# A change to a kernel

A Trainium2 kernel in raw Bass. Each change is traced through the code before it is run; then its result is given, and at the end why.

## The inputs

From the reference program:

~~~python
kernel_name = 'mk_xattn_seq_d1_seqx_r8_9db978'
~~~

The reference program's inputs, by name, type and shape:

~~~text
x: float32 [8, 56, 256]
ctx_2048: float32 [8, 1500, 256]
L0_xattn_ln1_scale: float32 [256]
L0_xattn_ln1_offset: float32 [256]
L0_xattn_wq1: float32 [256, 2048]
L0_xattn_bq1: float32 [2048]
L0_xattn_wk1: float32 [256, 2048]
L0_xattn_bk1: float32 [2048]
L0_xattn_wv1: float32 [256, 2048]
L0_xattn_bv1: float32 [2048]
L0_xattn_wo1: float32 [2048, 256]
L0_xattn_bo1: float32 [256]
L0_xattn_bias_k1: float32 [1, 1, 16, 128]
L0_xattn_bias_v1: float32 [1, 1, 16, 128]
L0_xattn_ln2_scale: float32 [256]
L0_xattn_ln2_offset: float32 [256]
L0_xattn_wq2: float32 [256, 2048]
L0_xattn_bq2: float32 [2048]
L0_xattn_wk2: float32 [256, 2048]
L0_xattn_bk2: float32 [2048]
L0_xattn_wv2: float32 [256, 2048]
L0_xattn_bv2: float32 [2048]
L0_xattn_wo2: float32 [2048, 256]
L0_xattn_bo2: float32 [256]
L0_xattn_bias_k2: float32 [1, 1, 16, 128]
L0_xattn_bias_v2: float32 [1, 1, 16, 128]
L0_xattn_ln_mlp_scale: float32 [256]
L0_xattn_ln_mlp_offset: float32 [256]
L0_xattn_w_fc1: float32 [256, 1024]
L0_xattn_b_fc1: float32 [1024]
L0_xattn_w_fc2: float32 [1024, 256]
L0_xattn_b_fc2: float32 [256]
~~~

## The kernel

This version passes the check below. Parts that the changes do not touch are left out, as marked.

~~~python
import concourse.bass as bass
from concourse import mybir
from contextlib import ExitStack
F32 = mybir.dt.float32
F32R = mybir.dt.float32r
ALU = mybir.AluOpType
ACT = mybir.ActivationFunctionType
X = mybir.AxisListType.X
ds = bass.ds
LAYERS, B, Q, D, H, K, T, F = 2, 8, 56, 256, 16, 128, 1500, 1024
P = 128
DC = D // P
ROWS = B * Q
RG = 4
RGP = ROWS // RG
FLAT = Q * H
TILES = FLAT // P
TQ = P // H
NT = B * TILES
CT = 125
XT = CT + 1
NCT = T // CT
PIECES = 4
PCT = NCT // PIECES
PT_COLS = T // PIECES
KEPT = (B - 1) * PIECES
BANK = 512
HALVES = 2
GT = (4, 3)
GROUPS = B * HALVES
STEPS = HALVES * NCT
LAYER_STEPS = B * STEPS
SUB_LAG, PV_LAG = 14, 17
RING = 4
NAT_STEPS = (9, 13, 17, 21)
TR_STEPS = (18, 22, 26, 30)
SPLIT_NEXT, SPLIT_SECOND = (12, 15), (0, 4)
QUARTER, QUARTERS = 32, 4
MOVES = QUARTERS * QUARTERS
TURNED = GROUPS - 1
TURN_STEP = 7
NAT_W = 2 * D + 2
FT = F // P
QUADS = H // 4
JOBS = 2 * H
SCALE = float(K) ** -0.5
LN_EPS = 1e-5
HI, LO = 0, 1
TERMS = ((HI, HI), (HI, LO), (LO, HI))
COL_LN = 0
COL_BQ = COL_LN + 3 * 2 * DC
COL_BV = COL_BQ + LAYERS * H
COL_B1 = COL_BV + LAYERS * H
N_COLS = COL_B1 + FT
INIT = 4
LN_CHAIN = 4
EXTRA = 80
LAST_HEAD = (H - 1) * TQ
def build(nc, x_rows, ctx_nat, ctx_tr, weights, cols, out_bias, head_rows, value_rows,
          ident_in, mask_in, pick_in, dk_rows, lb_flat, out):
    stack = ExitStack()
    with stack:
        place_at = [(nc.sbuf_base + 63) // 64 * 64]
        def sb(name, shape, dtype):
            size = 4
            for n in shape[1:]:
                size *= n
            at = place_at[0]
            place_at[0] += (size + 31) // 32 * 32
            return nc.alloc_sbuf_tensor_at(name, shape, dtype, offset=at)
        def sem(name):
            return stack.enter_context(nc.semaphore(name))
# ... lines 73 to 76 left out
        xres = sb("xres", [RGP, RG, D], F32)
        ident = sb("ident", [P, P], F32)
# ... lines 79 to 103 left out
        N_TR, N_NAT = DC * 2 * T, NCT * NAT_W
# ... lines 105 to 128 left out
        cs = [sb(f"cs{u}", [P, 2, ROWS], F32R) for u in range(4)]
# ... lines 130 to 142 left out
        ht32 = sb("ht32", [P, DC, ROWS], F32)
# ... lines 144 to 152 left out
        psum = stack.enter_context(nc.psum_tensor("psum", [P, 8 * BANK], F32))
        bank = [psum[:, i * BANK:(i + 1) * BANK] for i in range(8)]
        S_BANK = [bank[0], bank[1]]
        O_BANK = [bank[2 + j] for j in range(GT[0])]
        O_LAST = [bank[j] for j in range(GT[1])]
        NB_BANK, MT_BANK, OT_BANK = bank[6], bank[7], bank[7]
        OT_LAST = bank[1]
        PICK_BANK, LB_BANK, IDLE_BANK = bank[2], bank[4], bank[1]
        LN_BANK = [bank[7], bank[2]]
        Q_BANK = [bank[0], bank[1], bank[3], bank[4]]
        QP_BANK = [[bank[5], bank[6]], [bank[7], bank[2]]]
        C_BANK = [bank[0], bank[1], bank[7], bank[2]]
        Y_BANK = [bank[3], bank[4], bank[6], bank[5]]
        zeroed, filled = sem("zeroed"), sem("filled")
        x_in = [sem(f"x_in{g}") for g in range(RG)]
        tables_in, consts_in, bo_in = sem("tables_in"), sem("consts_in"), sem("bo_in")
        setup_step = sem("setup_step")
        cq_step, cq_ready, dv_ready = sem("cq_step"), sem("cq_ready"), sem("dv_ready")
        nat_in, tr_in = sem("nat_in"), sem("tr_in")
        nat_hi, nat_lo, tr_hi, tr_lo = sem("nat_hi"), sem("nat_lo"), sem("tr_hi"), sem("tr_lo")
        w_in = [sem(f"w_in{u}") for u in range(4)]
        w_hi, w_lo, w_used = sem("w_hi"), sem("w_lo"), sem("w_used")
# ... lines 175 to 178 left out
        ln_stats, ln_aggr, ln_chain, ln_pow = sem("ln_stats"), sem("ln_aggr"), sem("ln_chain"), sem("ln_pow")
        xn_ready, xt_mm = sem("xn_ready"), sem("xt_mm")
        h32_ready, h_hi, h_lo = sem("h32_ready"), sem("h_hi"), sem("h_lo")
        q_mm, q_hi, q_lo = sem("q_mm"), sem("q_hi"), sem("q_lo")
        qp_mm, qp_out = sem("qp_mm"), sem("qp_out")
        lb_mm, lb_rows_ready, lb_written = sem("lb_mm"), sem("lb_rows_ready"), sem("lb_written")
# ... lines 185 to 187 left out
        first_qs_hi, first_qs_lo = sem("first_qs_hi"), sem("first_qs_lo")
        most_qs_hi = sem("most_qs_hi")
        s_mm, copied, max_done = sem("s_mm"), sem("copied"), sem("max_done")
        mt_mm, max_ready, nb_mm = sem("mt_mm"), sem("max_ready"), sem("nb_mm")
        sub_done, exp_done, pt_lo, pv_mm = sem("sub_done"), sem("exp_done"), sem("pt_lo"), sem("pv_mm")
        rden_ready, pn_ready = sem("rden_ready"), sem("pn_ready")
        on_act, on_dve = sem("on_act"), sem("on_dve")
        ot_mm, ot_out, ot_last = sem("ot_mm"), sem("ot_out"), sem("ot_last")
        turned, moved = sem("turned"), sem("moved")
        pn_picked = sem("pn_picked")
        dv80_step, p80_hi, p80_lo = sem("dv80_step"), sem("p80_hi"), sem("p80_lo")
        pm_ready, oth_early, oth_hi, oth_lo = sem("pm_ready"), sem("oth_early"), sem("oth_hi"), sem("oth_lo")
        c_mm, c_hi, c_lo, g32_ready = sem("c_mm"), sem("c_hi"), sem("c_lo"), sem("g32_ready")
        y_mm, xb_ready, saved, x_ready = sem("y_mm"), sem("xb_ready"), sem("saved"), sem("x_ready")
        out_written = sem("out_written")
        settled = sem("settled")
        N_TABLES, N_CONSTS = 2, 2
        def settle(eng):
            eng.sem_inc(settled, 1)
        started_by = {
            "pe": [w_used, xt_mm, q_mm, qp_mm, lb_mm, s_mm, mt_mm, nb_mm, pv_mm, ot_mm, pn_picked, c_mm, y_mm],
            "act": [saved, w_hi, h_hi, q_hi, qp_out, most_qs_hi, first_qs_hi, copied, exp_done, on_act, ot_out,
                    p80_hi, oth_early, oth_hi, c_hi, g32_ready],
            "dve": [filled, x_ready, ln_stats, ln_aggr, ln_chain, xn_ready, h32_ready, h_lo, dk_ready, cq_step, cq_ready,
                    dv_ready, gp_ready, gp_used, q_lo, first_qs_lo, lb_rows_ready, nat_hi, tr_hi, max_done,
                    max_ready, sub_done, rden_ready, pn_ready, on_dve, ot_last, turned, moved, p80_lo,
                    oth_lo, c_lo, xb_ready],
            "pool": [zeroed, setup_step, nat_lo, tr_lo, w_lo, ln_pow, qs_hi, qs_lo, pt_lo, dv80_step, pm_ready],
        }
        def start(eng, name):
            for counter in started_by[name]:
                eng.sem_inc(counter, INIT)
        qt_tiles = qt[:].rearrange("p n c r -> p c n r")
        def head_rows_of(h):
            return qt[:].rearrange("p n c (h e) -> p c n h e", h=H, e=TQ)[:, :, :, ds(h, 1)].rearrange(
                "p c n a e -> p c n (a e)")
        def of_tiles(ap):
            return ap.rearrange("p (n r) -> p n r", r=P)
        def by_tile(ap):
            return ap.rearrange("p c (n e) -> p c n e", e=TQ)
        def ctx_tr_chunk(half, part, c):
            at = (half * 2 + part) * T + c * CT
            return ctx[:, at:at + CT]
        def keys_of(c):
            return XT if c == 0 else CT
        def ctx_nat_hi(c):
            at = N_TR + c * NAT_W
            return ctx[0:keys_of(c), at:at + D + 2]
        def ctx_nat_lo(c):
            at = N_TR + c * NAT_W + D + 2
            return ctx[0:keys_of(c), at:at + D]
        def as_f32(ap):
            return ap.bitcast(F32)
        def piece_views(p):
            nat = ctx[0:CT, ds(p * (PCT * NAT_W) + N_TR, PCT * NAT_W)].rearrange("p (t d) -> p t d", t=PCT)
            tr = ctx[:, 0:N_TR].rearrange("p (c h t) -> p c h t", c=DC, h=2)[:, :, :, ds(p * PT_COLS, PT_COLS)]
            return nat[:, :, 0:D], nat[:, :, D + 2:NAT_W], tr[:, :, HI], tr[:, :, LO]
        def slot(h, c):
            return slots[h][0:CT, c, :]
        def logits(h, c):
            return slots[h][0:keys_of(c), c, :]
        def split_weights(h, part, c):
            return pt[0:keys_of(c), part, c % RING, 0:GT[h] * P]
        def scores(h, k):
            return S_BANK[k % 2][0:CT, 0:GT[h] * P]
        def shift(h, c):
            return NB_BANK[0:keys_of(c), 0:GT[h] * P]
        def most_heads(ap):
            return ap.rearrange("p (n r) -> p n r", r=P)[:, :, 0:LAST_HEAD]
        def last_head(ap):
            return ap.rearrange("p c (n r) -> p c n r", r=P)[:, :, :, LAST_HEAD:P]
        def lagging(k, lag):
            i = k - lag
            h, c = divmod(i % STEPS, NCT)
            return i, h, c
        def batch_at(l, b):
            return b if l == 0 else b * -1 + (B - 1)
        def tiles_of(batch, h):
            return ds(batch * TILES + h * GT[0], GT[h])
        block = stack.enter_context(nc.Block())
        @block.sync
        def _(sp):
            def load_weight(job, u, products):
                sp.wait_ge(w_lo, INIT + job - 3)
                settle(sp)
                if products is not None:
                    sp.wait_ge(gp_ready, INIT + products)
                    settle(sp)
                sp.dma_start(w_raw[u][:], weights[ds(job, 1)].rearrange("a p n -> (a p) n")).then_inc(w_in[u], 16)
            def load_bias(m):
                sp.wait_ge(xb_ready, INIT + m * RG)
                sp.dma_start(bo[:], out_bias[m:m + 1, :].rearrange("a n -> (a n)").partition_broadcast(RGP)).then_inc(
                    bo_in, 16)
            def load_dk_first(m):
                sp.wait_ge(gp_used, INIT + m * H)
                sp.dma_start(dk_first[:], dk_rows[m:m + 1, 0:4 * K].rearrange(
                    "a n -> (a n)").partition_broadcast(P)).then_inc(dk_first_in, 16)
            def load_nat(batch, n, p):
                sp.wait_ge(nat_lo, INIT + n)
                settle(sp)
                sp.dma_start(nat_stage[:], ctx_nat[ds(batch, 1), ds(p, 1)].rearrange(
                    "a b t c d -> (a b t) c d")).then_inc(nat_in, 16)
            def load_tr(batch, n, p):
                sp.wait_ge(tr_lo, INIT + n)
                settle(sp)
                sp.dma_start(tr_stage[:], ctx_tr[ds(batch, 1), ds(p, 1)].rearrange(
                    "a b p c t -> (a b p) c t")).then_inc(tr_in, 16)
            for g in range(2):
                sp.dma_start(xres[:, g], x_rows[:, g]).then_inc(x_in[g], 16)
            sp.dma_start(hrow[:], head_rows).then_inc(hrow_in, 16)
            sp.dma_start(ident[:], ident_in).then_inc(tables_in, 16)
            sp.dma_start(col[:], cols).then_inc(tables_in, 16)
            sp.wait_ge(dk_ready, INIT + 1)
# ... lines 301 to 325 left out
                def extra_row(b, h):
                    return lb_flat[l:l + 1, ds(batch_at(l, b) * FLAT + h * GT[0] * P, GT[h] * P)]
                def load_extra(b, h, first):
                    if not first:
                        sp.wait_ge(mt_mm, INIT + l * GROUPS + b * 2 + (h - 1))
                        settle(sp)
                    sp.dma_start(t_max[h][CT:XT, :], extra_row(b, h)).then_inc(max_row_in[h], 16)
                    if not first:
                        sp.wait_ge(pt_lo, INIT + l * LAYER_STEPS + b * STEPS + (h * NCT - STEPS + 1))
                        settle(sp)
                    sp.dma_start(slots[h][CT:XT, 0, :], extra_row(b, h)).then_inc(slot_row_in[h], 16)
# ... lines 337 to 406 left out
            def weight_lo(job, u):
                pool.wait_ge(w_hi, INIT + job + 1)
                settle(pool)
                nc.gpsimd.tensor_tensor(w[u][:, LO, :], w_raw[u][:], as_f32(w[u][:, HI, :]),
                                        ALU.subtract).then_inc(w_lo, 1)
            def nat_part_lo(n, p):
                _, lo_part, _, _ = piece_views(p)
                hi_part = piece_views(p)[0]
                pool.wait_ge(nat_hi, INIT + n + 1)
                settle(pool)
                nc.gpsimd.tensor_tensor(lo_part, nat_stage[:], as_f32(hi_part), ALU.subtract).then_inc(nat_lo, 1)
            def tr_part_lo(n, p):
                hi_part, lo_part = piece_views(p)[2:]
                pool.wait_ge(tr_hi, INIT + n + 1)
                settle(pool)
                nc.gpsimd.tensor_tensor(lo_part, tr_stage[:], as_f32(hi_part), ALU.subtract).then_inc(tr_lo, 1)
            def split_q(b, h, half, n):
                src = qt_tiles[:, half, ds(b * TILES + h * GT[0], GT[h])]
                nc.gpsimd.tensor_copy(of_tiles(qs[h][:, HI, half]), src).then_inc(qs_hi, 1)
                pool.wait_ge(qs_hi, INIT + n + 1)
                settle(pool)
                nc.gpsimd.tensor_tensor(of_tiles(qs[h][:, LO, half]), src, of_tiles(as_f32(qs[h][:, HI, half])),
                                        ALU.subtract).then_inc(qs_lo, 1)
            def norm(m):
                pool.wait_ge(ln_chain, INIT + m * LN_CHAIN + 1)
                settle(pool)
                nc.gpsimd.tensor_tensor(ln_y[:], ln_v[:], minus_half[:], ALU.pow).then_inc(ln_pow, 1)
# ... lines 434 to 466 left out
                def weights_lo(b, i, h, c):
                    pool.wait_ge(exp_done, INIT + l * LAYER_STEPS + b * STEPS + (i + 1))
                    settle(pool)
                    nc.gpsimd.tensor_tensor(split_weights(h, LO, c), logits(h, c),
                                            as_f32(split_weights(h, HI, c)), ALU.subtract).then_inc(pt_lo, 1)
# ... lines 472 to 519 left out
                def mask_extra(h, s, free):
                    pool.wait_ge(c_mm, INIT + free)
                    settle(pool)
                    nc.gpsimd.tensor_tensor(pm[s][:], as_f32(p80[:]), mask[:, ds(h, 1)].to_broadcast([EXTRA, ROWS]),
                                            ALU.mult).then_inc(pm_ready, 1)
# ... lines 525 to 544 left out
        def _(pe):
            mm = nc.tensor.matmul
            def keep_busy(n):
                for _ in range(n):
                    mm(IDLE_BANK[:, 0:P], filler[:], filler[:], start=True, stop=True)
            def norm_transposes(m):
                for g in range(RG):
                    pe.wait_ge(xn_ready, INIT + m * RG + g + 1)
                    settle(pe)
                    for c in range(DC):
                        last = nc.tensor.transpose(LN_BANK[c][:, g * RGP:(g + 1) * RGP],
                                                   xn[:, g, c * P:(c + 1) * P], ident[0:RGP, 0:RGP])
                        if g == RG - 1:
                            last.then_inc(xt_mm, 1)
            def first_queries(m, n, job):
                def term(u, a, part, c):
                    return mm(Q_BANK[u][:, 0:ROWS], w[u][:, a, c * P:(c + 1) * P], ht[:, part, c, :],
                              start=(a, part, c) == (HI, HI, 0), stop=(part, c) == (LO, DC - 1))
                pe.wait_ge(w_hi, INIT + job + 2)
                for c in range(DC):
                    pe.wait_ge(h_hi, INIT + m * DC + c + 1)
                    for u in range(2):
                        term(u, HI, HI, c)
# ... lines 568 to 570 left out
                        term(u, LO, HI, c)
                for c in range(DC):
                    pe.wait_ge(h_lo, INIT + m * DC + c + 1)
                    for u in range(2):
                        last = term(u, HI, LO, c)
                        if c == DC - 1:
                            last.then_inc(q_mm, 1)
            def residual(m):
                pe.wait_ge(xb_ready, INIT + m * RG + RG)
                for g in range(RG):
                    mm(Y_BANK[g][0:RGP, 0:D], ident[0:RGP, 0:RGP], xres[:, g, :], start=True, stop=False)
            def project(out_bank, u, moving, ready, more):
                for m, terms in ((HI, (HI, LO)), (LO, (HI,))):
                    counter, value, step = ready[m]
                    for c in range(DC):
                        if c == 0 or step:
                            pe.wait_ge(counter, value + c * step)
                        for a in terms:
                            last = mm(out_bank, w[u][:, a, c * P:(c + 1) * P], moving(m, c),
                                      start=(m, c, a) == (HI, 0, HI), stop=(not more and (m, c) == (LO, DC - 1)))
                return last
            def h_ready(m):
                return (h_hi, INIT + m * DC + 1, 1), (h_lo, INIT + m * DC + 1, 1)
            def queries(u, n, job):
                pe.wait_ge(w_lo, INIT + job + 1)
                pe.wait_ge(q_lo, INIT + n - 3)
                project(Q_BANK[u][:, 0:ROWS], u, lambda m, c: ht[:, m, c, :], h_ready(l), False).then_inc(q_mm, 1)
            def carried_queries(u, n):
                bank_of = QP_BANK[u % 2]
                pe.wait_ge(qp_out, INIT + 2 * (n - 1))
                pe.wait_ge(q_lo, INIT + n + 1)
                for c in range(DC):
                    for a, m in TERMS:
                        last = mm(bank_of[c][:, 0:ROWS], w[u][:, a, D + c * P:D + (c + 1) * P], qh[u][:, m, :],
                                  start=(a, m) == (HI, HI), stop=(a, m) == (LO, HI))
                    last.then_inc(qp_mm if c == 0 else w_used, 1)
            def score_chunk(h, c, k, first_of=None):
                R = GT[h] * P
                terms = [(half, a, m) for half in range(DC) for a, m in TERMS]
                if first_of is not None:
                    terms = [(half, a, m) for m in (HI, LO) for half in range(DC) for a in (HI, LO)[:2 - m]]
                for half, a, m in terms:
                    if first_of is not None and (half, a) == (0, HI):
                        pe.wait_ge(first_qs_lo if m else first_qs_hi, INIT + first_of + 1)
                    last = mm(scores(h, k), ctx_tr_chunk(half, a, c), qs[h][:, m, half, 0:R],
                              start=(half, a, m) == terms[0], stop=(half, a, m) == terms[-1])
                last.then_inc(s_mm, 1)
            def max_transposes(h):
                for j in range(GT[h]):
                    last = nc.tensor.transpose(MT_BANK[:, j * XT:(j + 1) * XT], t_max[h][:, j * P:(j + 1) * P],
                                               ident[0:XT, 0:XT])
                last.then_inc(mt_mm, 1)
            def spread_max(h):
                for j in range(GT[h]):
                    last = nc.tensor.transpose(NB_BANK[0:XT, j * P:(j + 1) * P],
                                               mx_group[:, j:j + 1].to_broadcast([P, XT]), ident[:])
                last.then_inc(nb_mm, 1)
            def weighted_context(h, c, j, out_bank):
                hi, lo = (split_weights(h, a, c)[:, j * P:(j + 1) * P] for a in (HI, LO))
                mm(out_bank[:, 0:D + 2], hi, ctx_nat_hi(c), start=(c == 0), stop=False, skip_group_check=True)
                mm(out_bank[:, 0:D], hi, ctx_nat_lo(c), start=False, stop=False, skip_group_check=True)
                return mm(out_bank[:, 0:D + 2], lo, ctx_nat_hi(c), start=False, stop=(c == NCT - 1),
                          skip_group_check=True)
            def context_transposes(j0, j1, out_bank):
                n = j1 - j0
                for half in range(DC):
                    for j in range(j0, j1):
                        at = (half * n + (j - j0)) * P
                        last = nc.tensor.transpose(out_bank[:, at:at + P], on[:, j, half * P:(half + 1) * P], ident[:])
                last.then_inc(ot_mm, 1)
            def head_context(u, n, job, extra):
                s = u % 2
                pe.wait_ge(w_lo, INIT + job + 1)
                pe.wait_ge(c_lo, INIT + n - 3)
                if extra:
                    project(C_BANK[u][:, 0:ROWS], u, lambda m, c: oth[s][:, m, c, :],
                            ((oth_hi, INIT + n + 1, 0), (oth_lo, INIT + n + 1, 0)), True)
                    pe.wait_ge(pm_ready, INIT + n + 1)
                    mm(C_BANK[u][:, 0:ROWS], dv80[:], pm[s][:], start=False, stop=True).then_inc(c_mm, 1)
                else:
                    project(C_BANK[u][:, 0:ROWS], u, lambda m, c: ht[:, m, c, :], h_ready(LAYERS),
                            False).then_inc(c_mm, 1)
            def first_contexts(n, job):
                for u in range(2):
                    pe.wait_ge(w_lo, INIT + job + u + 1)
                    pe.wait_ge(c_lo, INIT + n + u - 3)
                    project(C_BANK[u][:, 0:ROWS], u, lambda m, c, u=u: oth[u][:, m, c, :],
                            ((oth_hi, INIT + n + u + 1, 0), (oth_lo, INIT + n + u + 1, 0)), True)
                for u in range(2):
                    pe.wait_ge(pm_ready, INIT + n + u + 1)
                    mm(C_BANK[u][:, 0:ROWS], dv80[:], pm[u][:], start=False, stop=True).then_inc(c_mm, 1)
            def row_group(u, g, first, last_head):
                rows = slice(g * RGP, (g + 1) * RGP)
                for a, m in TERMS:
                    last = mm(Y_BANK[g][0:RGP, 0:D], cs[u][:, a, rows], w[u][:, m, D:2 * D],
                              start=first and (a, m) == (HI, HI), stop=last_head and (a, m) == (LO, HI))
                return last
            def output_rows(u, n, first):
                pe.wait_ge(c_lo, INIT + n + 1)
                for g in range(RG):
                    last = row_group(u, g, first, False)
                last.then_inc(w_used, 1)
            def last_output_rows(n):
                pe.wait_ge(c_lo, INIT + n + 1)
                for g in range(2):
                    row_group(2, g, False, False)
                pe.wait_ge(c_lo, INIT + n + 2)
                for g in range(2):
                    row_group(3, g, False, True).then_inc(y_mm, 1)
                for g in range(2, RG):
                    row_group(2, g, False, False)
                    last = row_group(3, g, False, True)
                    if g == 2:
                        last.then_inc(y_mm, 1)
                last.then_inc(w_used, 2)
            def output_quad(n, job, extra, first, last_quad):
                for u in range(4):
                    if extra and first and u == 0:
                        output_rows(0, n, False)
                        head_context(2, n + 2, job + 2, True)
                    elif not (last_quad and u >= 2):
                        head_context((u + 2) % 4, n + (u + 2), job + (u + 2), extra)
                        output_rows(u, n + u, first and u == 0)
                if last_quad:
                    last_output_rows(n + 2)
            start(pe, "pe")
            pe.wait_ge(filled, INIT + 1)
            keep_busy(12)
            pe.wait_ge(tables_in, 16 * N_TABLES)
            norm_transposes(0)
            keep_busy(4)
            for l in range(LAYERS):
                def extra_logits():
                    pe.wait_ge(gp_used, INIT + (l + 1) * H)
                    settle(pe)
                    pe.wait_ge(q_lo, INIT + (l + 1) * H)
                    for c in range(DC):
                        last = mm(LB_BANK[0:H, 0:ROWS], g_cols[:, c, :], ht32[:, c, :],
                                  start=(c == 0), stop=(c == DC - 1))
                    last.then_inc(lb_mm, 1)
                def query_quad(quad, first_quad, last_quad):
                    for u in range(4):
                        ahead = u + 2 if first_quad and u == 0 else u + 1
                        if not (last_quad and u == 3) and not (first_quad and u == 1):
                            queries(ahead % 4, l * H + quad * 4 + ahead, l * JOBS + quad * 4 + ahead)
                        carried_queries(u, l * H + quad * 4 + u)
                first_queries(l, l * H, l * JOBS)
                pe.wait_ge(saved, INIT + l * RG)
                query_quad(0, True, False)
                with pe.Fori(1, QUADS - 1) as quad:
# ... lines 721 to 739 left out
                def batch_steps(b, first, tail):
                    for k in range(PV_LAG if tail else STEPS):
# ... lines 742 to 759 left out
                        if c == 1 and (h == 1 or not first) and k < NCT + (0 if tail else 2):
                            pe.wait_ge(max_ready, INIT + group)
                            pe.wait_ge(sub_done, INIT + (group - 1) * NCT)
                            spread_max(1 - h)
                batch_steps(0, True, False)
                with pe.Fori(1, B) as b:
                    batch_steps(b, False, False)
                batch_steps(B, False, True)
                pe.wait_ge(on_act, INIT + (l + 1) * (2 * GROUPS) - 2)
                pe.wait_ge(on_dve, INIT + (l + 1) * (3 * B) - 1)
                residual(l)
                pe.wait_ge(on_act, INIT + (l + 1) * (2 * GROUPS) - 1)
                pe.wait_ge(on_dve, INIT + (l + 1) * (3 * B))
                context_transposes(0, 2, OT_BANK)
                pe.wait_ge(on_act, INIT + (l + 1) * (2 * GROUPS))
                context_transposes(2, GT[1], OT_LAST)
                pe.wait_ge(consts_in, 16 * N_CONSTS)
                pe.wait_ge(pn_ready, INIT + (l + 1) * GROUPS)
                settle(pe)
                for j in range(TQ):
                    last = mm(PICK_BANK[0:EXTRA, j * NT:(j + 1) * NT], pick[:, j, :], pn_extra[:],
                              start=(j == 0), stop=True, skip_group_check=True)
                last.then_inc(pn_picked, 1)
                heads, jobs = l * H, l * JOBS + H
                first_contexts(heads, jobs)
                output_quad(heads, jobs, True, True, False)
                with pe.Fori(1, QUADS - 1) as quad:
                    output_quad(heads + quad * 4, jobs + quad * 4, True, False, False)
                output_quad(heads + 4 * (QUADS - 1), jobs + 4 * (QUADS - 1), True, False, True)
                keep_busy(15)
                norm_transposes(l + 1)
                keep_busy(4)
            for u in range(2):
                head_context(u, LAYERS * H + u, LAYERS * JOBS + u, False)
            output_quad(LAYERS * H, LAYERS * JOBS, False, True, False)
            output_quad(LAYERS * H + 4, LAYERS * JOBS + 4, False, False, True)
        @block.scalar
        def _(act):
            go = nc.scalar.activation
            def weight_hi(job, u, n_raw):
                act.wait_ge(w_in[u], n_raw * 16 + 16)
                act.wait_ge(w_used, INIT + job - 3)
                go(w[u][:, HI, :], w_raw[u][:], ACT.Copy).then_inc(w_hi, 1)
            def norm(m):
                at = m * (2 * DC) + COL_LN
                act.wait_ge(xt_mm, INIT + m * DC + DC)
                go(ht[:, HI, 0, :], LN_BANK[0][:, 0:ROWS], ACT.Identity, bias=col[:, ds(at + DC, 1)],
                   scale=col[:, ds(at, 1)]).then_inc(h_hi, 1)
                act.wait_ge(h32_ready, INIT + m * DC + 1)
                go(ht[:, HI, 1, :], ht32[:, 1, :], ACT.Copy).then_inc(h_hi, 1)
            for g in range(2, RG):
                act.dma_start(xres[:, g], x_rows[:, g]).then_inc(x_in[g], 16)
            for u in range(2):
                act.dma_start(w_raw[u][:], weights[u]).then_inc(w_in[u], 16)
# ... lines 814 to 816 left out
            for u in range(4):
                act.wait_ge(w_in[u], 16)
                go(w[u][:, HI, :], w_raw[u][:], ACT.Copy).then_inc(w_hi, 1)
                if u == 1:
                    act.wait_ge(tables_in, 16 * N_TABLES)
                    norm(0)
            for l in range(LAYERS):
                first_at = batch_at(l, 0) * TILES
                def query_hi(u, h):
                    act.wait_ge(q_mm, INIT + l * H + h + 1)
                    go(qh[u][:, HI, :], Q_BANK[u][:, 0:ROWS], ACT.Identity,
                       bias=col[:, ds(l * H + h + COL_BQ, 1)]).then_inc(q_hi, 1)
# ... lines 829 to 853 left out
                def weights_hi(b, i, h, c):
                    act.wait_ge(sub_done, INIT + l * LAYER_STEPS + b * STEPS + (i + 1))
                    act.wait_ge(pv_mm, INIT + l * LAYER_STEPS + b * STEPS + (i + 1 - RING))
                    go(split_weights(h, HI, c), logits(h, c), ACT.Exp)
                    go(logits(h, c), logits(h, c), ACT.Exp).then_inc(exp_done, 1)
                def normalized(b, h, out_banks):
                    act.wait_ge(pn_ready, INIT + l * GROUPS + b * 2 + (h + 1))
                    act.wait_ge(turned, INIT + l * TURNED + b * 2 + h)
                    for j in range(0, GT[h], 2):
                        go(on[:, j], out_banks[j][:, 0:D], ACT.Copy,
                           scale=rden[:, ds(batch_at(l, b) * TILES + (h * GT[0] + j), 1)]).then_inc(on_act, 1)
# ... lines 865 to 897 left out
                go(qt_tiles[:, :, last_at - GT[1]:last_at - 1],
                   OT_BANK[:, 0:DC * 2 * P].rearrange("p (c n r) -> p c n r", c=DC, r=P), ACT.Copy).then_inc(ot_out, 1)
                act.wait_ge(ot_out, INIT + l + 1)
                act.wait_ge(ot_last, INIT + l + 1)
                act.wait_ge(moved, INIT + (l + 1) * (TURNED * MOVES * 16))
                for s in range(2):
                    go(by_tile(oth[s][:, HI])[:, :, late], head_rows_of(s)[:, :, late],
                       ACT.Copy).then_inc(oth_hi, 1)
                act.wait_ge(pn_picked, INIT + l + 1)
                go(p80[:].rearrange("p (t e) -> p t e", e=TQ), PICK_BANK[0:EXTRA, 0:ROWS].rearrange(
                    "p (e t) -> p t e", e=TQ), ACT.Copy).then_inc(p80_hi, 1)
                def context_hi(h, s, free):
                    act.wait_ge(c_mm, INIT + free)
                    go(by_tile(oth[s][:, HI]), head_rows_of(h), ACT.Copy).then_inc(oth_hi, 1)
                def head_context(u, h):
                    act.wait_ge(c_mm, INIT + l * H + h + 1)
                    go(cs[u][:, HI, :], C_BANK[u][:, 0:ROWS], ACT.Identity,
                       bias=col[:, ds(l * H + h + COL_BV, 1)]).then_inc(c_hi, 1)
                for u in range(2):
                    head_context(u, u)
                    context_hi(u + 2, u, l * H + (u + 1))
                def output_quad(quad, first_quad, last_quad):
                    for u in range(4):
                        if first_quad and u == 0:
                            weight_hi(l * JOBS + (H + 4), 0, l * 8 + 5)
                        if not (last_quad and u >= 2):
                            head_context((u + 2) % 4, quad * 4 + (u + 2))
                        if not last_quad:
                            context_hi(quad * 4 + (u + 4), u % 2, l * H + quad * 4 + (u + 3))
                        if not (first_quad and u == 0):
                            weight_hi(l * JOBS + quad * 4 + (H + 4 + u), u, l * 8 + quad + 5)
                output_quad(0, True, False)
                with act.Fori(1, QUADS - 1) as quad:
                    output_quad(quad, False, False)
                output_quad(QUADS - 1, False, True)
                for g in range(RG):
                    act.wait_ge(xn_ready, INIT + (l + 1) * RG + g + 1)
                    go(xres[:, g, :], Y_BANK[g][0:RGP, 0:D], ACT.Copy).then_inc(saved, 1)
                norm(l + 1)
            def gelu(f):
                n = LAYERS * H + f
                act.wait_ge(c_mm, INIT + n + 1)
                act.wait_ge(c_lo, INIT + n - 1)
                go(g32[f % 2][:], C_BANK[f % 4][:, 0:ROWS], ACT.Gelu,
                   bias=col[:, COL_B1 + f:COL_B1 + f + 1]).then_inc(g32_ready, 1)
                act.wait_ge(g32_ready, INIT + f + 1)
                go(cs[f % 4][:, HI, :], g32[f % 2][:], ACT.Copy).then_inc(c_hi, 1)
            for f in range(FT):
                gelu(f)
                if 2 <= f < 6:
                    weight_hi(LAYERS * JOBS + (f + 2), f - 2, LAYERS * 8 + 1)
        @block.vector
        def _(dve):
            V = nc.vector
            def rows_of(m, g):
                return Y_BANK[g][0:RGP, 0:D] if m else xres[:, g, :]
            def statistics(m, g):
                V.bn_stats(ln_stat[:, g, :], rows_of(m, g)).then_inc(ln_stats, 1)
            def aggregate(m, g):
                dve.wait_ge(ln_stats, INIT + m * RG + g + 1)
                V.bn_aggr(ln_mv[:, g, :], ln_stat[:, g, :]).then_inc(ln_aggr, 1)
            def norm(m, while_waiting, while_turning):
                base = m * LN_CHAIN
                dve.wait_ge(ln_aggr, INIT + m * RG + RG)
                V.tensor_scalar(ln_v[:], ln_mv[:, :, 1], LN_EPS, None, ALU.add).then_inc(ln_chain, 1)
                while_waiting()
                dve.wait_ge(ln_pow, INIT + m + 1)
                V.scalar_tensor_tensor(ln_t[:], ln_v[:], -0.5, ln_y[:], ALU.mult, ALU.mult).then_inc(ln_chain, 1)
                dve.wait_ge(ln_chain, INIT + base + 2)
                V.tensor_tensor(ln_u[:], ln_t[:], ln_y[:], ALU.mult).then_inc(ln_chain, 1)
                dve.wait_ge(ln_chain, INIT + base + 3)
                V.scalar_tensor_tensor(ln_r[:], ln_u[:], 1.5, ln_y[:], ALU.add, ALU.mult).then_inc(ln_chain, 1)
                dve.wait_ge(ln_chain, INIT + base + 4)
                for g in range(RG):
                    V.tensor_scalar(xn[:, g, :], rows_of(m, g), ln_mv[:, g, 0:1], ln_r[:, g:g + 1],
                                    ALU.subtract, ALU.mult).then_inc(xn_ready, 1)
                while_turning()
                if m == 0:
                    dve.wait_ge(tables_in, 16 * N_TABLES)
                for c in (1, 0):
                    dve.wait_ge(xt_mm, INIT + m * DC + DC)
                    if c == 0:
                        dve.wait_ge(h_hi, INIT + m * DC + 1)
                    at = m * (2 * DC) + (COL_LN + c)
                    V.tensor_scalar(ht32[:, c, :], LN_BANK[c][:, 0:ROWS], col[:, ds(at, 1)], col[:, ds(at + DC, 1)],
                                    ALU.mult, ALU.add).then_inc(h32_ready, 1)
                dve.wait_ge(h32_ready, INIT + m * DC + DC)
                for c in range(DC):
                    dve.wait_ge(h_hi, INIT + m * DC + c + 1)
                    V.tensor_tensor(ht[:, LO, c, :], ht32[:, c, :], as_f32(ht[:, HI, c, :]),
                                    ALU.subtract).then_inc(h_lo, 1)
            def add_bias(m):
                dve.wait_ge(bo_in, m * 16 + 16)
                dve.wait_ge(saved, INIT + m * RG)
                for g in range(RG):
                    V.tensor_tensor(xres[:, g, :], xres[:, g, :], bo[:], ALU.add).then_inc(xb_ready, 1)
            def nat_part_hi(n, p):
                hi_part = piece_views(p)[0]
                dve.wait_ge(nat_in, n * 16 + 16)
                V.tensor_copy(hi_part, nat_stage[:]).then_inc(nat_hi, 1)
            def tr_part_hi(n, p):
                hi_part = piece_views(p)[2]
                dve.wait_ge(tr_in, n * 16 + 16)
                V.tensor_copy(hi_part, tr_stage[:]).then_inc(tr_hi, 1)
            def rows_complete(n, jobs, g):
                if g < RG - 1:
                    dve.wait_ge(y_mm, INIT + n * (RG - 1) + g + 1)
                else:
                    dve.wait_ge(w_used, INIT + jobs)
            def output_statistics(m, jobs):
                for g in range(RG):
                    rows_complete(m - 1, jobs, g)
                    statistics(m, g)
                    if g > 0:
                        aggregate(m, g - 1)
                aggregate(m, RG - 1)
            def output_sum():
                dve.wait_ge(xb_ready, INIT + LAYERS * RG + RG)
                for g in range(RG):
                    rows_complete(LAYERS, LAYERS * JOBS + FT, g)
                    V.tensor_tensor(xres[:, g, :], Y_BANK[g][0:RGP, 0:D], xres[:, g, :], ALU.add).then_inc(x_ready, 1)
            def key_bias_product(m, h, u, n_raw, first):
                s = u % 2
                dk = dk_first[:, u * K:(u + 1) * K] if first else dk_rest[:, ds((h - 4) * K, K)]
                dve.wait_ge(w_in[u], n_raw * 16 + 16)
                V.tensor_tensor(g_prod[s][:], w_raw[u][:, 0:DC * K].rearrange("p (c k) -> p c k", c=DC),
                                dk.rearrange("p (a k) -> p a k", a=1).to_broadcast([P, DC, K]),
                                ALU.mult).then_inc(gp_ready, 1)
                dve.wait_ge(gp_ready, INIT + m * H + h + 1)
                V.tensor_reduce(g_cols[:, :, ds(h, 1)], g_prod[s][:], X, ALU.add).then_inc(gp_used, 1)
            def bias_differences():
                dve.wait_ge(dk_ready, INIT + 1)
                V.tensor_tensor(hprod[:], hdiff[:], hrow[:, 2], ALU.mult).then_inc(cq_step, 1)
                dve.wait_ge(cq_step, INIT + 1)
                V.tensor_reduce(cq[:], hprod[:], X, ALU.add).then_inc(cq_ready, 1)
            def value_difference():
                dve.wait_ge(vrow_in, 3 * 16)
                V.tensor_tensor(dv[:], vrow[:, 0], vrow[:, 1], ALU.subtract).then_inc(dv_ready, 1)
# ... lines 1036 to 1045 left out
            for l in range(LAYERS):
                first_at = batch_at(l, 0) * TILES
                def query_lo(u, h):
                    dve.wait_ge(q_hi, INIT + l * H + h + 1)
                    V.scalar_tensor_tensor(qh[u][:, LO, :], Q_BANK[u][:, 0:ROWS], col[:, ds(l * H + h + COL_BQ, 1)],
                                           as_f32(qh[u][:, HI, :]), ALU.add, ALU.subtract).then_inc(q_lo, 1)
                def query_quad(quad, first_quad, last_quad):
                    for u in range(4):
                        h = quad * 4 + u
                        if not (last_quad and u == 3) and not (first_quad and u == 0):
                            query_lo((u + 1) % 4, quad * 4 + (u + 1))
                        if not (first_quad and u < 2) and not (last_quad and u >= 2):
                            key_bias_product(l, quad * 4 + (u + 2), (u + 2) % 4, l * 8 + quad + (u + 2) // 4, False)
                        if l == 0 and u == 1:
                            nat_part_hi(quad, quad)
                        if l == 0 and u == 3:
                            tr_part_hi(quad, quad)
# ... lines 1063 to 1087 left out
                def shifted(b, i, h, c):
                    if c == 0:
                        dve.wait_ge(copied, INIT + l * LAYER_STEPS + b * STEPS + (i + NCT))
                        dve.wait_ge(slot_row_in[h], (l * B + b) * 16 + (i // STEPS + 1) * 16)
                        dve.wait_ge(nb_mm, INIT + l * GROUPS + b * 2 + (i // NCT + 1))
                    V.tensor_tensor(logits(h, c), logits(h, c), shift(h, c), ALU.subtract).then_inc(sub_done, 1)
                def chunk_max(b, k, h, c):
                    done = (l * GROUPS + b * 2 + h) * (NCT - 1)
                    dve.wait_ge(s_mm, INIT + l * LAYER_STEPS + b * STEPS + (k + 1))
                    if c == 1:
                        dve.wait_ge(copied, INIT + l * LAYER_STEPS + b * STEPS + k)
                        before = slot(h, 0)
                    else:
                        dve.wait_ge(max_done, INIT + done + (c - 1))
                        before = t_max[h][0:CT]
                    V.tensor_tensor(t_max[h][0:CT], scores(h, k), before, ALU.max).then_inc(max_done, 1)
                def group_max(b, h):
                    group = l * GROUPS + b * 2 + h
                    n = GT[h]
                    dve.wait_ge(mt_mm, INIT + group + 1)
                    V.tensor_reduce(mx_group[:, 0:n], MT_BANK[:, 0:n * XT].rearrange("p (j t) -> p j t", j=n),
                                    X, ALU.max).then_inc(max_ready, 1)
# ... lines 1110 to 1122 left out
                def turn_context(b, h):
                    dve.wait_ge(on_act, INIT + l * (2 * GROUPS) + b * 4 + (2 * h + 2))
                    dve.wait_ge(on_dve, INIT + l * (3 * B) + b * 3 + (2 + h))
                    dve.wait_ge(moved, INIT + (l * TURNED + b * 2 + h) * (MOVES * 16))
                    V.transpose(turn[:, 0:GT[h]], on[:, 0:GT[h]]).then_inc(turned, 1)
# ... lines 1128 to 1159 left out
                def early_lo(s):
                    dve.wait_ge(oth_early, INIT + l * 2 + s + 1)
                    V.tensor_tensor(by_tile(oth[s][:, LO])[:, :, early], head_rows_of(s)[:, :, early],
                                    by_tile(as_f32(oth[s][:, HI]))[:, :, early], ALU.subtract)
# ... lines 1164 to 1174 left out
                def context_lo(h, s):
                    dve.wait_ge(oth_hi, INIT + l * H + h + 1)
                    V.tensor_tensor(by_tile(oth[s][:, LO]), head_rows_of(h), by_tile(as_f32(oth[s][:, HI])),
                                    ALU.subtract).then_inc(oth_lo, 1)
                def head_context(u, h):
                    dve.wait_ge(c_hi, INIT + l * H + h + 1)
                    V.scalar_tensor_tensor(cs[u][:, LO, :], C_BANK[u][:, 0:ROWS], col[:, ds(l * H + h + COL_BV, 1)],
                                           as_f32(cs[u][:, HI, :]), ALU.add, ALU.subtract).then_inc(c_lo, 1)
# ... lines 1183 to 1189 left out
                def output_quad(quad, last_quad):
                    for u in range(4):
                        if last_quad and l + 1 < LAYERS:
                            if u == 0:
                                dve.wait_ge(dk_first_in, (l + 1) * 16 + 16)
                            key_bias_product(l + 1, u, u, (l + 1) * 8, True)
                        if not (last_quad and u >= 2):
                            head_context((u + 2) % 4, quad * 4 + (u + 2))
                        if not last_quad:
                            context_lo(quad * 4 + (u + 4), u % 2)
# ... lines 1200 to 1211 left out
def kernel(**inputs):
# ... lines 1213 to 1216 left out
    def both(name):
        return np.stack([a[f"{name}1"], a[f"{name}2"]])
    def wide(wm):
        return wm.reshape(DC, P, -1, P).transpose(2, 1, 0, 3).reshape(-1, P, D)
    def pack(first, second):
        return np.concatenate([first, second], axis=2)
# ... lines 1223 to 1255 left out
    aps = {k: nc.dram_tensor(k, v.shape, F32, kind="ExternalInput").ap() for k, v in arrays.items()}
    out = nc.dram_tensor("out_rows", (RGP, RG, D), F32, kind="ExternalOutput").ap()
    dk_rows = nc.dram_tensor("dk_rows", (LAYERS, H * K), F32, kind="Internal").ap()
    lb_flat = nc.dram_tensor("lb_flat", (LAYERS, NT * P), F32, kind="Internal").ap()
# ... lines 1260 to 1263 left out
~~~

## The check

Each version is built for the chip and then run in the instruction-level simulator with its race detector on. The run must end, and the outputs must be finite and agree with the reference within bounds. A version can fail by a data race, a semaphore race, a deadlock, NaN or inf, wrong values, a read of memory that it has not written, or a refusal by the build. The simulator fills memory that was never written with NaN and refuses most reads of bytes that still belong to an earlier tile. The race detector takes semaphore waits and drains, with what follows from them, as order. Queue order serves between TensorE's matmuls and transposes, except in the row-tile case below; on another engine it does not order a compute instruction's write after an earlier compute instruction's read, whatever the distance. It also counts as data races, when nothing orders them, two engines on one PSUM bank and 32-partition quadrant, reads included; two matmuls from different row tiles of one tiling mode into one bank and quadrant; and two Pool instructions in which different Q7 cores both read or both write the same 16 partitions, the cores being counted from each operand's start partition. A wait on an engine's compute instruction covers its earlier compute instructions. Most reads of SBUF or PSUM bytes last written under another tensor's name are refused, padding included.

## Change 1, to the kernel above

~~~diff
--- before.py
+++ after.py
@@ -162,6 +162,7 @@
         Q_BANK = [bank[0], bank[1], bank[3], bank[4]]
         QP_BANK = [[bank[5], bank[6]], [bank[7], bank[2]]]
         C_BANK = [bank[0], bank[1], bank[7], bank[2]]
+        YT_BANK = [bank[6], bank[5]]
         Y_BANK = [bank[3], bank[4], bank[6], bank[5]]
         zeroed, filled = sem("zeroed"), sem("filled")
         x_in = [sem(f"x_in{g}") for g in range(RG)]
@@ -198,19 +199,21 @@
         dv80_step, p80_hi, p80_lo = sem("dv80_step"), sem("p80_hi"), sem("p80_lo")
         pm_ready, oth_early, oth_hi, oth_lo = sem("pm_ready"), sem("oth_early"), sem("oth_hi"), sem("oth_lo")
         c_mm, c_hi, c_lo, g32_ready = sem("c_mm"), sem("c_hi"), sem("c_lo"), sem("g32_ready")
-        y_mm, xb_ready, saved, x_ready = sem("y_mm"), sem("xb_ready"), sem("saved"), sem("x_ready")
+        y_mm, yt_mm, yt_act, yt_dve, rows_mm = (
+            sem("y_mm"), sem("yt_mm"), sem("yt_act"), sem("yt_dve"), sem("rows_mm"))
+        xb_ready, saved, x_ready = sem("xb_ready"), sem("saved"), sem("x_ready")
         out_written = sem("out_written")
         settled = sem("settled")
         N_TABLES, N_CONSTS = 2, 2
         def settle(eng):
             eng.sem_inc(settled, 1)
         started_by = {
-            "pe": [w_used, xt_mm, q_mm, qp_mm, lb_mm, s_mm, mt_mm, nb_mm, pv_mm, ot_mm, pn_picked, c_mm, y_mm],
-            "act": [saved, w_hi, h_hi, q_hi, qp_out, most_qs_hi, first_qs_hi, copied, exp_done, on_act, ot_out,
+            "pe": [w_used, xt_mm, q_mm, qp_mm, lb_mm, s_mm, mt_mm, nb_mm, pv_mm, ot_mm, pn_picked, c_mm, y_mm, yt_mm, rows_mm],
+            "act": [saved, yt_act, w_hi, h_hi, q_hi, qp_out, most_qs_hi, first_qs_hi, copied, exp_done, on_act, ot_out,
                     p80_hi, oth_early, oth_hi, c_hi, g32_ready],
             "dve": [filled, x_ready, ln_stats, ln_aggr, ln_chain, xn_ready, h32_ready, h_lo, dk_ready, cq_step, cq_ready,
                     dv_ready, gp_ready, gp_used, q_lo, first_qs_lo, lb_rows_ready, nat_hi, tr_hi, max_done,
-                    max_ready, sub_done, rden_ready, pn_ready, on_dve, ot_last, turned, moved, p80_lo,
+                    max_ready, sub_done, rden_ready, pn_ready, on_dve, yt_dve, ot_last, turned, moved, p80_lo,
                     oth_lo, c_lo, xb_ready],
             "pool": [zeroed, setup_step, nat_lo, tr_lo, w_lo, ln_pow, qs_hi, qs_lo, pt_lo, dv80_step, pm_ready],
         }
@@ -577,8 +580,10 @@
                             last.then_inc(q_mm, 1)
             def residual(m):
                 pe.wait_ge(xb_ready, INIT + m * RG + RG)
-                for g in range(RG):
-                    mm(Y_BANK[g][0:RGP, 0:D], ident[0:RGP, 0:RGP], xres[:, g, :], start=True, stop=False)
+                for half in range(DC):
+                    for g in range(RG):
+                        mm(YT_BANK[half][:, g * RGP:(g + 1) * RGP], xres[:, g, half * P:(half + 1) * P],
+                           ident[0:RGP, 0:RGP], start=(g == 0), stop=False)
             def project(out_bank, u, moving, ready, more):
                 for m, terms in ((HI, (HI, LO)), (LO, (HI,))):
                     counter, value, step = ready[m]
@@ -683,15 +688,49 @@
                     if g == 2:
                         last.then_inc(y_mm, 1)
                 last.then_inc(w_used, 2)
+            def output_half(u, half, last_head):
+                for a, m in TERMS:
+                    last = mm(YT_BANK[half][:, 0:ROWS], w[u][:, m, D + half * P:D + (half + 1) * P], cs[u][:, a, :],
+                              start=False, stop=last_head and (a, m) == (LO, HI))
+                return last
+            def output_cols(u, n):
+                pe.wait_ge(c_lo, INIT + n + 1)
+                for half in range(DC):
+                    last = output_half(u, half, False)
+                last.then_inc(w_used, 1)
+            def last_output_cols(n):
+                pe.wait_ge(c_lo, INIT + n + 1)
+                for half in range(DC):
+                    output_half(2, half, False)
+                pe.wait_ge(c_lo, INIT + n + 2)
+                output_half(3, 0, True).then_inc(yt_mm, 1)
+                output_half(3, 1, True).then_inc(w_used, 2)
+            def turn_back(l):
+                def turned(g, half):
+                    return nc.tensor.transpose(Y_BANK[g][0:RGP, half * P:(half + 1) * P],
+                                               ht32[:, half, g * RGP:(g + 1) * RGP], ident[:])
+                pe.wait_ge(yt_act, INIT + l + 1)
+                for g in range(RG - 1):
+                    turned(g, 0)
+                pe.wait_ge(yt_dve, INIT + l + 1)
+                for g in range(RG - 1):
+                    turned(g, 1).then_inc(rows_mm, 1)
+                turned(RG - 1, 0)
+                turned(RG - 1, 1).then_inc(rows_mm, 1)
             def output_quad(n, job, extra, first, last_quad):
                 for u in range(4):
                     if extra and first and u == 0:
-                        output_rows(0, n, False)
+                        output_cols(0, n)
                         head_context(2, n + 2, job + 2, True)
                     elif not (last_quad and u >= 2):
                         head_context((u + 2) % 4, n + (u + 2), job + (u + 2), extra)
-                        output_rows(u, n + u, first and u == 0)
-                if last_quad:
+                        if extra:
+                            output_cols(u, n + u)
+                        else:
+                            output_rows(u, n + u, first and u == 0)
+                if last_quad and extra:
+                    last_output_cols(n + 2)
+                elif last_quad:
                     last_output_rows(n + 2)
             start(pe, "pe")
             pe.wait_ge(filled, INIT + 1)
@@ -786,6 +825,8 @@
                 with pe.Fori(1, QUADS - 1) as quad:
                     output_quad(heads + quad * 4, jobs + quad * 4, True, False, False)
                 output_quad(heads + 4 * (QUADS - 1), jobs + 4 * (QUADS - 1), True, False, True)
+                keep_busy(3)
+                turn_back(l)
                 keep_busy(15)
                 norm_transposes(l + 1)
                 keep_busy(4)
@@ -930,6 +971,8 @@
                 with act.Fori(1, QUADS - 1) as quad:
                     output_quad(quad, False, False)
                 output_quad(QUADS - 1, False, True)
+                act.wait_ge(yt_mm, INIT + l + 1)
+                go(ht32[:, 0, :], YT_BANK[0][:, 0:ROWS], ACT.Copy).then_inc(yt_act, 1)
                 for g in range(RG):
                     act.wait_ge(xn_ready, INIT + (l + 1) * RG + g + 1)
                     go(xres[:, g, :], Y_BANK[g][0:RGP, 0:D], ACT.Copy).then_inc(saved, 1)
@@ -999,14 +1042,16 @@
                 hi_part = piece_views(p)[2]
                 dve.wait_ge(tr_in, n * 16 + 16)
                 V.tensor_copy(hi_part, tr_stage[:]).then_inc(tr_hi, 1)
-            def rows_complete(n, jobs, g):
+            def rows_complete(jobs, g):
                 if g < RG - 1:
-                    dve.wait_ge(y_mm, INIT + n * (RG - 1) + g + 1)
+                    dve.wait_ge(y_mm, INIT + g + 1)
                 else:
                     dve.wait_ge(w_used, INIT + jobs)
             def output_statistics(m, jobs):
+                dve.wait_ge(w_used, INIT + jobs)
+                V.tensor_copy(ht32[:, 1, :], YT_BANK[1][:, 0:ROWS]).then_inc(yt_dve, 1)
                 for g in range(RG):
-                    rows_complete(m - 1, jobs, g)
+                    dve.wait_ge(rows_mm, INIT + (m - 1) * RG + g + 1)
                     statistics(m, g)
                     if g > 0:
                         aggregate(m, g - 1)
@@ -1014,7 +1059,7 @@
             def output_sum():
                 dve.wait_ge(xb_ready, INIT + LAYERS * RG + RG)
                 for g in range(RG):
-                    rows_complete(LAYERS, LAYERS * JOBS + FT, g)
+                    rows_complete(LAYERS * JOBS + FT, g)
                     V.tensor_tensor(xres[:, g, :], Y_BANK[g][0:RGP, 0:D], xres[:, g, :], ALU.add).then_inc(x_ready, 1)
             def key_bias_product(m, h, u, n_raw, first):
                 s = u % 2
~~~

### Trace

1. Hunks in order.
 - Names: `YT_BANK = [bank[6], bank[5]]` overlaps `Y_BANK[2]` and `Y_BANK[3]`.
 - Semaphores: `yt_mm`, `yt_act`, `yt_dve` and `rows_mm` are new, with entries in `started_by`.
 - `residual`: eight matmuls put xres transposed into banks 6 and 5.
 - PE: `output_half`, `output_cols`, `last_output_cols` and `turn_back` are new, and `output_quad` picks by `extra`. `keep_busy(3)` and `turn_back(l)` precede `keep_busy(15)`.
 - ACT: copies bank 6 to `ht32[:, 0, :]`.
 - DVE: copies bank 5 to `ht32[:, 1, :]`. Statistics then wait on `rows_mm`, and `rows_complete` loses `n`.

2. Shapes in `residual`. ROWS = 448, RGP = 112, DC = 2. `xres[:, g, half*P:(half+1)*P]` is [112,128] stationary and `ident[0:112,0:112]` is moving, so the output is [128,112]. Its columns run 0:112, 112:224, 224:336 and 336:448 of 512. Each half has its own bank. Both operands are F32 in SBUF, which is legal.

3. Does `start=(g == 0)` give right values for g = 1..3? `start=True` clears bank 6 over the quadrants written, and M = 128 covers all four. Per the Trainium skill's PSUM page, a later matmul without it overwrites where the bit is clear. So g = 1 finds columns 112:224 clear, overwrites them and sets the bits. The same holds for g = 2 and 3. Stale values from `NB_BANK` (bank 6) or `O_BANK[3]` (bank 5) do not leak in.

4. Is the grouping acceptable? The passing code gives `skip_group_check=True` where a `start=False` output differs from the opened range (`weighted_context`, and the pick loop, whose groups are already stopped). Here g = 1..3 and then `[:, 0:ROWS]` differ from the opened 0:112, with no such flag. What the check compares is not printed. The bank's group stays open from g = 0 until `stop` in `output_half(3, ...)`, so a check per zero region is satisfied, while one per exact range might not be. This remains an open risk and cannot be turned into a finding.

5. `output_half` algebra. The old form was `cs[rows].T @ w[:, m, D:2D]`. The new form is `w[:, m, D+half*P...].T @ cs[:, a, :]`, [128 of d, 448 rows], which is the transpose. TERMS still pairs a with cs and m with w. Both operands are F32R and N = 448 fits one bank. All columns have set bits after step 3, so the sums accumulate.

6. Are the banks free at `residual(l)`? Its waits on `xb_ready`, `on_act` and `on_dve` are unchanged, and it now touches only banks 5 and 6, a subset of the former 3, 4, 5 and 6. Banks 3 and 4 are first written in `turn_back`, later on the same queue.

7. Count of `w_used`. Each layer gives H from `carried_queries`. `output_cols` runs for u = 0..3 in quad 0 and in the middle quads, and for u = 0,1 in the last quad: 4+8+2 = 14. The last matmul adds 2, making 16. The total per layer is 32 = JOBS, as before. ACT's `weight_hi` at u = 3 of the last quad waits for INIT+(l+1)*JOBS, which the last matmul supplies before any PE wait on `yt_act`. ACT can therefore reach its `yt_mm` wait and no cycle forms. `w[2]` and `w[3]` are released only after their last reads.

8. `yt_mm`: one increment per layer, wait INIT+l+1. ACT reads bank 6 and PE writes bank 5 in `output_half(3, 1)`, so the banks are distinct. `keep_busy(3)` then writes bank 1, which is `C_BANK[1]`. Its readers ended before the `c_lo` value waited on in `last_output_cols`, since DVE's head_context waits on `c_hi` first. Ordered.

9. DVE: `dve.wait_ge(w_used, INIT + jobs)`. The call is left out, but the removed `rows_complete` used the same argument for the last group, hence (l+1)*JOBS. DVE reads bank 5 then, while PE may be writing banks 1, 3, 4 and 6. Could PE be in bank 5? `turned(3, 0)` and `turned(3, 1)` are issued after the `yt_dve` wait, so no.

10. Could PE overwrite bank 6 while ACT reads it? `turned(2, 0)` follows `pe.wait_ge(yt_act, INIT + l + 1)`, attached to ACT's copy. This closes the overlap of `YT_BANK[0]` with `Y_BANK[2]`.

11. Transposes: `ht32[:, half, g*112:(g+1)*112]` is [128,112], ident is [128,128] and the output is [112,128] at columns half*128. F32 into F32 PSUM. The half-1 transpose clears bits in the bank but leaves half-0 data, so the whole [112,256] row group is readable.

12. `rows_mm`: increments in order g = 0,1,2 and then 3 on `turned(3,1)`, four per layer. DVE waits (m-1)*4+g+1 with m = l+1. At l = 1, g = 0 it waits 5 beyond INIT. When DVE reads bank 3 at g = 0, PE's remaining transposes of `turn_back` are in 4, 6 or 5. Because `turned(0..2, 0)` were issued earlier and PE completes in order, the count covers both halves.

13. ht32 as scratch: earlier readers are PE `extra_logits`, DVE's `h_lo` subtraction and ACT's copy of `ht32[:, 1, :]`. PE's own reads precede `yt_mm` and the final `w_used`. PE waited on the full `h_lo` and `h_hi` in `first_queries`/`h_ready`, so DVE's and ACT's reads precede both new writes transitively. The later writer is DVE in `norm(l+1)`, after `xt_mm`, which PE raises behind `turn_back`. Both read-before-write and ACT's write are ordered through PE. Whether a left-out tensor shares these bytes is not visible.

14. xres: PE's residual reads precede ACT's rewrite, through `rows_mm`, DVE and `xn_ready`. ACT's new copy precedes the `saved` loop on its own queue, and DVE does not need `saved` to finish `xn`. No circular wait: PE needs ACT and DVE copies, and each needs only finished PE matmuls.

15. MLP path: `extra` is False, so `output_rows` with `start=first` and `last_output_rows` remain. `y_mm` now rises only there: g = 0,1,2, three times. `rows_complete` waits INIT+1..3, matching. Banks 3 to 6 were last read by ACT's `saved` copies, before ACT's `norm(l+1)` raises the `h_hi` that PE waits on.

16. Starts: `rows_mm` and `yt_mm` are started by pe, `yt_act` by act and `yt_dve` by dve, each the sole incrementer. All INIT+ waits agree. The local `turned` shadows the semaphore only inside `turn_back`. No SBUF is added.

17. Precision: a full F32 product with identity and F32 copies add no split, so the rounding stays at the former level.

18. Weighing: values, bank sharing and counts close. The riskiest new access is the reuse of banks 6 and 5 as both YT and Y. The `yt_act` and `yt_dve` waits in `turn_back` close it. What remains is the group check without the skip flag in `residual`, on which no printed line decides. The forecast is a pass.

Verdict before the run: it passes the check (chance of passing: 73 in 100).

### Result

The version passed the check. It also gave the right result on a Trainium2 chip.

## Why change 1 passed

A near version failed with a data race:

~~~text
PsumBankConflict: PSUM bank conflict (core 0): DVE READ(psum) and the earlier PE WRITE(psum) both use PSUM bank 3, partitions 0-31, and nothing orders them: the earlier instruction is PE instruction #3737 and engine DVE is only synchronized with PE instructions through #3736.
Prior Instruction I-4384 :  PE Matmult out=[dt.float32@psum_set+1920:[[4096, 112], [1, 128]]] in=[dt.float32@ident_53_set:[[128, 128], [1, 128]], dt.float32@ht32_113_set+560:[[896, 128], [1, 112]]] start_tensor_calc=True stop_tensor_calc=True is_transpose=True tile_size=(128, 128) tile_position=(0, 0)  update:S[rows_mm]++1
[cut]
~~~

From that version to this one (the hunks that bear on the fault; one other is left out):

~~~diff
--- before.py
+++ after.py
@@ -164,5 +164,4 @@
         C_BANK = [bank[0], bank[1], bank[7], bank[2]]
         YT_BANK = [bank[6], bank[5]]
-        ROW_BANK = [bank[3], bank[4]]
         Y_BANK = [bank[3], bank[4], bank[6], bank[5]]
         zeroed, filled = sem("zeroed"), sem("filled")
@@ -269,6 +268,4 @@
         def tiles_of(batch, h):
             return ds(batch * TILES + h * GT[0], GT[h])
-        def layer_rows(g):
-            return ROW_BANK[g // 2][0:RGP, g % 2 * D:(g % 2 + 1) * D]
         block = stack.enter_context(nc.Block())
         @block.sync
@@ -710,11 +707,15 @@
                 output_half(3, 1, True).then_inc(w_used, 2)
             def turn_back(l):
-                for half, copied_by in enumerate((yt_act, yt_dve)):
-                    pe.wait_ge(copied_by, INIT + l + 1)
-                    for g in range(RG):
-                        last = nc.tensor.transpose(layer_rows(g)[:, half * P:(half + 1) * P],
-                                                   ht32[:, half, g * RGP:(g + 1) * RGP], ident[:])
-                        if half == DC - 1:
-                            last.then_inc(rows_mm, 1)
+                def turned(g, half):
+                    return nc.tensor.transpose(Y_BANK[g][0:RGP, half * P:(half + 1) * P],
+                                               ht32[:, half, g * RGP:(g + 1) * RGP], ident[:])
+                pe.wait_ge(yt_act, INIT + l + 1)
+                for g in range(RG - 1):
+                    turned(g, 0)
+                pe.wait_ge(yt_dve, INIT + l + 1)
+                for g in range(RG - 1):
+                    turned(g, 1).then_inc(rows_mm, 1)
+                turned(RG - 1, 0)
+                turned(RG - 1, 1).then_inc(rows_mm, 1)
             def output_quad(n, job, extra, first, last_quad):
                 for u in range(4):
@@ -993,5 +994,5 @@
             V = nc.vector
             def rows_of(m, g):
-                return layer_rows(g) if m else xres[:, g, :]
+                return Y_BANK[g][0:RGP, 0:D] if m else xres[:, g, :]
             def statistics(m, g):
                 V.bn_stats(ln_stat[:, g, :], rows_of(m, g)).then_inc(ln_stats, 1)
~~~

The change lets DVE start `statistics(m, g)` after each single `rows_mm` increment, while PE goes on transposing later row groups. The deciding rule is in the check and on the PSUM page of the Trainium skill: two engines may not be in one bank and quadrant at once, even at disjoint columns.

Here `Y_BANK = [bank[3], bank[4], bank[6], bank[5]]` gives each row group its own bank. When DVE reads bank 3 for g = 0, PE's remaining half-1 transposes go to banks 4 and 6, then group 3 to bank 5.

The near version had `ROW_BANK = [bank[3], bank[4]]` and `layer_rows`, so groups 0 and 1 shared bank 3. Its message shows PE writing `psum_set+1920`: 1920 − 3·512 = 384 = 256 + 128, which is g = 1, half 1. The source `ht32_113_set+560` is 448 + 112, the same pair. DVE was synchronized only through #3736, likely the g = 0, half-1 transpose; the DVE access is likely the `bn_stats` of group 0.

Banks 6 and 5 hold the transposed sums first. The `yt_act` wait stands before any write of `turn_back` to bank 6. Both `turned(RG - 1, ...)` calls come after the `yt_dve` wait, so DVE's copy out of bank 5 has ended.

The trace in hindsight. The forecast was right. Step 12 decided it: it follows DVE into bank 3 for g = 0 and finds PE in "4, 6 or 5", which is just what the near version lacked. Steps 9 and 10 close the reuse of banks 5 and 6. Step 4 left the missing `skip_group_check=True` in `residual` open; the build and the run settle that it is accepted. Step 9 took the left-out call's `jobs` value from the old use of the same argument. Step 13 could not see whether a left-out tensor shares the bytes of `ht32`; the pass shows no fault from that.

To carry over. When a consumer is released per row group while TensorE still writes later groups, check that no remaining write lands in the bank and quadrant being read; disjoint columns do not help. Where an accumulator bank is reused as output, place its first new write after the wait on the copy that empties it.
